# A change to a kernel

A Trainium2 kernel in raw Bass. Each change is traced through the code before it is run; then its result is given, and at the end why.

## The reference

~~~python
import numpy as np
import jax
import jax.numpy as jnp
def _softmax(x, axis=-1):
    return jax.nn.softmax(x, axis=axis)
def _gelu(x):
    return jax.nn.gelu(x, approximate=True)
def _silu(x):
    return jax.nn.silu(x)
def _sigmoid(x):
    return jax.nn.sigmoid(x)
def _layernorm(x, axis=-1, eps=1e-05):
    m = jnp.mean(x, axis=axis, keepdims=True)
    v = jnp.var(x, axis=axis, keepdims=True)
    return (x - m) / jnp.sqrt(v + eps)
def _scatter_add(tgt, idx, src, axis=0):
    return tgt.at[idx].add(src)
def _segment_sum(src, seg, n):
    return jax.ops.segment_sum(src, seg, n)
kernel_name = 'mk_adj_preln_d1_adj_r2_1dba7e'
def setup_inputs(seed: int=0):
    np.random.seed(seed)
    _w = jnp.asarray
    def _rec_inputs():
        import jax
        import jax.numpy as jnp
        _gk = jax.random.key(seed)
        x = -0.0002928 + 1 * jax.random.normal(jax.random.fold_in(_gk, 1), (4096, 256), jnp.float32)
        _a = jax.random.bernoulli(jax.random.fold_in(_gk, 2), 0.000488281, (4096, 4096))
        _a = jnp.logical_or(_a, jnp.swapaxes(_a, -1, -2))
        _a = jnp.logical_or(_a, jnp.eye(4096, dtype=bool))
        _af = _a.astype(jnp.float32)
        _af = _af * jax.random.uniform(jax.random.fold_in(_gk, 3), (4096, 4096), jnp.float32, 0.05, 1)
        adj = _af
        return (x, adj)
    x, adj = _rec_inputs()
    def _L0_gnn_setup():
        import jax, jax.numpy as jnp
        import numpy as np
        N = 4096
        DIN = 256
        DOUT = 256
        key = jax.random.key(seed)
        k1, k2, k3 = jax.random.split(key, 3)
        x = jax.random.normal(k1, (N, DIN), dtype=jnp.float32)
        adj = jax.random.uniform(k2, (N, N), dtype=jnp.float32)
        W = jax.random.normal(k3, (DIN, DOUT), dtype=jnp.float32) * (1.0 / np.sqrt(DIN))
        b = jnp.zeros((DOUT,), dtype=jnp.float32)
        return {'x': x, 'adj': adj, 'W': W, 'b': b}
    _L0_gnn_all = _L0_gnn_setup()
    _L0_gnn_in = {k: v for k, v in _L0_gnn_all.items() if k in ('W', 'b')}
    del _L0_gnn_all
    return {'x': x, 'adj': adj, 'L0_gnn_W': _L0_gnn_in['W'], 'L0_gnn_b': _L0_gnn_in['b']}
def reference(x, adj, L0_gnn_W, L0_gnn_b):
    import jax
    import jax.numpy as jnp
    def _L0_gnn_ref(x, adj, W, b):
        import jax, jax.numpy as jnp
        import numpy as np
        N = 4096
        DIN = 256
        DOUT = 256
        rowsum = adj.sum(axis=1)
        d_inv_sqrt = jnp.where(rowsum > 0, rowsum ** (-0.5), 0.0)
        normalized_adj = d_inv_sqrt[:, None] * adj * d_inv_sqrt[None, :]
        support = normalized_adj @ x
        out = support @ W + b
        return jax.nn.relu(out)
    h = jnp.maximum(_layernorm(x, axis=-1), 0.0)
    x = x + _L0_gnn_ref(h, adj, L0_gnn_W, L0_gnn_b)
    return x
_drawn_inputs = setup_inputs
def setup_inputs(seed=0):
    import zlib
    import numpy as np
    out = dict(_drawn_inputs(seed))
    spreads = {'L0_gnn_b': (0.0, 0.1)}
    factors = {}
    for name, (base, spread) in spreads.items():
        noise = np.random.default_rng([zlib.crc32(name.encode()), seed]).standard_normal(out[name].shape)
        drawn = base * np.exp(spread * noise) if base else spread * noise
        out[name] = jnp.asarray(drawn.astype(out[name].dtype))
    for name, factor in factors.items():
        out[name] = (out[name] * factor).astype(out[name].dtype)
    return out
~~~

## The kernel

This version passes the check below.

~~~python
from contextlib import ExitStack
import numpy as np
import concourse.bass as bass
from concourse import mybir
ALU = mybir.AluOpType
ACT = mybir.ActivationFunctionType
F32 = mybir.dt.float32
F32R = mybir.dt.float32r
P = 128
DMA = 16
EPS = 1e-5
TINY = float(np.finfo(np.float32).tiny)
PW = 512
BW = PW // P
SW = 4
SLOT_PANELS = 1
TILES = SW * SLOT_PANELS
def at_least(eng, sem, value):
    if value > 0:
        eng.wait_ge(sem, value)
def build(nc, x, adj, adj_t, w, b, out):
    N, D = adj.shape[0], w.shape[0]
    NB = N // P
    NP = N // PW
    FD = D // P
    HALF = N // 2
    STEPS = NB // SW
    LAST = STEPS - 1
    SLOTS = NP // SLOT_PANELS
    NATS = 2 * SW // SLOTS
    HELD = 2
    LN = 4
    LA = 4
    RING = 2
    ROT = 2
    MOVED = NP - HELD
    adj_rows = adj.rearrange("(j p) (c k) -> j c p k", p=P, k=HALF)
    with ExitStack() as ctx:
        def sb(name, shape, dt=F32):
            return ctx.enter_context(nc.sbuf_tensor(name, shape, dt))
        def ps(name, shape):
            return ctx.enter_context(nc.psum_tensor(name, shape, F32))
        def sem(name):
            return ctx.enter_context(nc.semaphore(name))
        w_sb = sb("w_sb", [P, FD, D])
        b_sb = sb("b_sb", [P, D])
        minus_half = sb("minus_half", [P, BW])
        stats = sb("stats", [P, BW, 6])
        mean2 = sb("mean2", [P, BW])
        mean_dif = sb("mean_dif", [P, BW])
        mean_dif2 = sb("mean_dif2", [P, BW])
        m2 = sb("m2", [P, BW])
        m2_eps = sb("m2_eps", [P, BW])
        var = sb("var", [P, BW])
        minus_mean = sb("minus_mean", [P, NB])
        rstd = sb("rstd", [P, NB])
        part = sb("part", [P, NB, 2])
        row_sum = sb("row_sum", [P, NB])
        row_safe = sb("row_safe", [P, NB])
        row_pos = sb("row_pos", [P, NB])
        row_pow = sb("row_pow", [P, NB])
        d = sb("d", [P, NB])
        s = sb("s", [P, NB])
        h = [sb(f"h{e}", [P, BW, D]) for e in range(2)]
        G = sb("G", [P, NB, 2, D], F32R)
        acc = sb("acc", [P, NP, FD, PW])
        nat = [sb(f"nat{e}", [P, HALF]) for e in range(LN)]
        at = [sb(f"at{e}", [P, TILES, PW]) for e in range(LA)]
        hi = [sb(f"hi{e}", [P, TILES, PW], F32R) for e in range(RING)]
        lo = [sb(f"lo{e}", [P, TILES, PW], F32R) for e in range(RING)]
        x_out = [nat[e][:, 0:BW * D].rearrange("p (t f) -> p t f", f=D) for e in range(LN)]
        result = [nat[e][:, BW * D:2 * BW * D].rearrange("p (t f) -> p t f", f=D) for e in range(LN)]
        held = [ps(f"held{e}", [P, FD, PW]) for e in range(HELD)]
        moved = [ps(f"moved{e}", [P, FD, PW]) for e in range(ROT)]
        x_landed = [sem(f"x_landed{e}") for e in range(2)]
        w_landed = sem("w_landed")
        b_landed = sem("b_landed")
        nat_landed = [sem(f"nat_landed{e}") for e in range(LN)]
        at_landed = [sem(f"at_landed{e}") for e in range(LA)]
        x_out_landed = [sem(f"x_out_landed{e}") for e in range(LN)]
        consts_made = sem("consts_made")
        stats_made = sem("stats_made")
        rstd_ready = sem("rstd_ready")
        h_ready = sem("h_ready")
        nat_summed = sem("nat_summed")
        s_ready = sem("s_ready")
        G_hi_made = sem("G_hi_made")
        G_ready = sem("G_ready")
        hi_ready = sem("hi_ready")
        lo_ready = sem("lo_ready")
        panel_done = sem("panel_done")
        taken = sem("taken")
        total_ready = sem("total_ready")
        w_done = sem("w_done")
        scaled = sem("scaled")
        out_ready = sem("out_ready")
        stored = [sem(f"stored{e}") for e in range(LN)]
        pool_step = sem("pool_step")
        block = ctx.enter_context(nc.Block())
        def nats_after(k, q):
            m = 2 * SW * (k + 1) + q * NATS
            return range(m, m + NATS) if k < LAST else range(0)
        def fresh_x(k):
            return k * SW // BW if k * SW % BW == 0 else None
        def slot_done(g):
            return SLOT_PANELS * (g + 1)
        @block.sync
        def _(sp):
            def load_x(c):
                at_least(sp, G_ready, BW * (c - 1))
                sp.dma_start(h[c % 2][:, :, :], x[c]).then_inc(x_landed[c % 2], DMA)
            def load_nat(m):
                at_least(sp, nat_summed, m - LN + 1)
                sp.dma_start(nat[m % LN][:, :], adj_rows[m // 2, m % 2]).then_inc(nat_landed[m % LN], DMA)
            def load_slot(g):
                at_least(sp, lo_ready, g - LA + 1)
                sp.dma_start(at[g % LA][:, :, :], adj_t[g]).then_inc(at_landed[g % LA], DMA)
            load_x(0)
            for m in range(2 * SW):
                load_nat(m)
            for k in range(STEPS):
                if k < LAST and fresh_x(k + 1) is not None:
                    load_x(fresh_x(k + 1))
                if k == LAST:
                    sp.dma_start(w_sb[:, :, :], w.rearrange("(f p) n -> p f n", p=P)).then_inc(w_landed, DMA)
                    sp.dma_start(b_sb[:, :], b.partition_broadcast(P)).then_inc(b_landed, DMA)
                for q in range(SLOTS):
                    load_slot(SLOTS * k + q)
                    for m in nats_after(k, q):
                        load_nat(m)
            sp.wait_ge(nat_summed, 2 * NB)
            for i in range(LN):
                sp.dma_start(x_out[i], x[i]).then_inc(x_out_landed[i], DMA)
            for i in range(NP):
                sp.wait_ge(out_ready, i + 1)
                sp.dma_start(out[i], x_out[i % LN]).then_inc(stored[i % LN], DMA)
                if i + LN < NP:
                    sp.wait_ge(stored[i % LN], DMA)
                    sp.dma_start(x_out[i % LN], x[i + LN]).then_inc(x_out_landed[i % LN], DMA)
            for e in range(LN):
                sp.wait_ge(stored[e], DMA * (NP // LN))
        @block.scalar
        def _(act):
            def sum_nat(m):
                act.wait_ge(nat_landed[m % LN], DMA * (m // LN + 1))
                nc.scalar.activation(nat[m % LN][:, :], nat[m % LN][:, :], ACT.Copy,
                                     accum_out=part[:, m // 2, m % 2:m % 2 + 1]).then_inc(nat_summed, 1)
            def round_slot(g):
                act.wait_ge(at_landed[g % LA], DMA * (g // LA + 1))
                at_least(act, panel_done, slot_done(g - RING))
                nc.scalar.copy(hi[g % RING][:, :, :], at[g % LA][:, :, :]).then_inc(hi_ready, 1)
            def centre(j):
                own = h[j // BW % 2][:, j % BW, :]
                act.wait_ge(rstd_ready, j // BW + 1)
                nc.scalar.activation(own, own, ACT.Relu, bias=minus_mean[:, j:j + 1]).then_inc(h_ready, 1)
            for j in range(SW):
                for c in range(2):
                    sum_nat(2 * j + c)
                centre(j)
            for k in range(STEPS):
                for q in range(SLOTS):
                    round_slot(SLOTS * k + q)
                    for m in nats_after(k, q):
                        sum_nat(m)
                        if m % 2:
                            centre(m // 2)
        @block.gpsimd
        def _(pool):
            step = [0]
            def then(ins):
                step[0] += 1
                ins.then_inc(pool_step, 1)
                pool.wait_ge(pool_step, step[0])
            then(nc.gpsimd.memset(minus_half[:, :], -0.5))
            def moments(c):
                tiles = slice(c * BW, (c + 1) * BW)
                pool.wait_ge(stats_made, BW * (c + 1))
                then(nc.gpsimd.tensor_tensor(out=mean2[:, :], in0=stats[:, :, 1], in1=stats[:, :, 4], op=ALU.add))
                nc.gpsimd.tensor_scalar(minus_mean[:, tiles], mean2[:, :], -0.5, None, ALU.mult)
                then(nc.gpsimd.tensor_tensor(out=mean_dif[:, :], in0=stats[:, :, 1], in1=stats[:, :, 4],
                                             op=ALU.subtract))
                nc.gpsimd.tensor_tensor(out=m2[:, :], in0=stats[:, :, 2], in1=stats[:, :, 5], op=ALU.add)
                then(nc.gpsimd.tensor_tensor(out=mean_dif2[:, :], in0=mean_dif[:, :], in1=mean_dif[:, :],
                                             op=ALU.mult))
                nc.gpsimd.tensor_scalar(m2_eps[:, :], m2[:, :], 1.0 / D, EPS, ALU.mult, ALU.add)
                then(nc.gpsimd.tensor_scalar(mean_dif2[:, :], mean_dif2[:, :], 0.25, None, ALU.mult))
                then(nc.gpsimd.tensor_tensor(out=var[:, :], in0=mean_dif2[:, :], in1=m2_eps[:, :], op=ALU.add))
                nc.gpsimd.tensor_tensor(out=rstd[:, tiles], in0=var[:, :], in1=minus_half[:, :],
                                        op=ALU.pow).then_inc(rstd_ready, 1)
            def scale_of(j):
                one = slice(j, j + 1)
                pool.wait_ge(nat_summed, 2 * (j + 1))
                then(nc.gpsimd.tensor_tensor(out=row_sum[:, one], in0=part[:, j, 0:1], in1=part[:, j, 1:2],
                                             op=ALU.add))
                nc.gpsimd.tensor_scalar(row_pos[:, one], row_sum[:, one], 0.0, None, ALU.is_gt)
                then(nc.gpsimd.tensor_scalar(row_safe[:, one], row_sum[:, one], TINY, None, ALU.max))
                then(nc.gpsimd.tensor_tensor(out=row_pow[:, one], in0=row_safe[:, one], in1=minus_half[:, 0:1],
                                             op=ALU.pow))
                then(nc.gpsimd.tensor_tensor(out=d[:, one], in0=row_pow[:, one], in1=row_pos[:, one], op=ALU.mult))
                pool.wait_ge(rstd_ready, j // BW + 1)
                nc.gpsimd.tensor_tensor(out=s[:, one], in0=d[:, one], in1=rstd[:, one],
                                        op=ALU.mult).then_inc(s_ready, 1)
            for k in range(STEPS):
                if fresh_x(k) is not None:
                    moments(fresh_x(k))
                for j in range(SW * k, SW * (k + 1)):
                    scale_of(j)
        @block.vector
        def _(dve):
            def take_stats(c):
                dve.wait_ge(x_landed[c % 2], DMA * (c // 2 + 1))
                at_least(dve, rstd_ready, c)
                for t in range(BW):
                    nc.vector.bn_stats(stats[:, t, :], h[c % 2][:, t, :]).then_inc(stats_made, 1)
            def make_G(j):
                own = h[j // BW % 2][:, j % BW, :]
                dve.wait_ge(h_ready, j + 1)
                dve.wait_ge(s_ready, j + 1)
                nc.vector.tensor_scalar(G[:, j, 0, :], own, s[:, j:j + 1], None, ALU.mult).then_inc(G_hi_made, 1)
                dve.wait_ge(G_hi_made, j + 1)
                nc.vector.scalar_tensor_tensor(out=G[:, j, 1, :], in0=own, scalar=s[:, j:j + 1],
                                               in1=G[:, j, 0, :].bitcast(F32), op0=ALU.mult,
                                               op1=ALU.subtract).then_inc(G_ready, 1)
            def subtract(g):
                dve.wait_ge(hi_ready, g + 1)
                at_least(dve, panel_done, slot_done(g - RING))
                nc.vector.tensor_tensor(out=lo[g % RING][:, :, :], in0=at[g % LA][:, :, :],
                                        in1=hi[g % RING][:, :, :].bitcast(F32),
                                        op=ALU.subtract).then_inc(lo_ready, 1)
            def gather(k, i):
                n = MOVED * k + i - HELD
                dve.wait_ge(panel_done, NP * k + i + 1)
                if k == 0:
                    nc.vector.tensor_copy(acc[:, i, :, :], moved[n % ROT][:, :, :]).then_inc(taken, 1)
                else:
                    dve.wait_ge(taken, n - MOVED + 1)
                    nc.vector.tensor_tensor(out=acc[:, i, :, :], in0=moved[n % ROT][:, :, :], in1=acc[:, i, :, :],
                                            op=ALU.add).then_inc(taken, 1)
            def take_held(i):
                dve.wait_ge(panel_done, NP * LAST + i + 1)
                nc.vector.tensor_copy(acc[:, i, :, :], held[i][:, :, :]).then_inc(total_ready, 1)
            def finish(i):
                e = i % LN
                half = BW // 2
                for a in range(2):
                    dve.wait_ge(w_done, 2 * i + a + 1)
                    for t in range(half):
                        tile = half * a + t
                        nc.vector.scalar_tensor_tensor(
                            out=result[e][:, tile, :], in0=held[i % HELD][:, a, t * D:(t + 1) * D],
                            scalar=d[:, BW * i + tile:BW * i + tile + 1], in1=b_sb[:, :], op0=ALU.mult,
                            op1=ALU.add).then_inc(scaled, 1)
                dve.wait_ge(scaled, BW * (i + 1))
                dve.wait_ge(x_out_landed[e], DMA * (i // LN + 1))
                nc.vector.scalar_tensor_tensor(out=x_out[e], in0=result[e], scalar=0.0, in1=x_out[e], op0=ALU.max,
                                               op1=ALU.add).then_inc(out_ready, 1)
            take_stats(0)
            for j in range(SW):
                make_G(j)
            subtract(0)
            subtract(1)
            for k in range(LAST):
                fresh = fresh_x(k + 1)
                for q in range(SLOTS):
                    g = SLOTS * k + q
                    if fresh is not None and q == 0:
                        take_stats(fresh)
                    for i in range(SLOT_PANELS * q, SLOT_PANELS * (q + 1)):
                        if i >= HELD:
                            gather(k, i)
                    if q == SLOTS - 1:
                        for m in nats_after(k, q):
                            if m % 2:
                                make_G(m // 2)
                    subtract(g + 2)
                    if q < SLOTS - 1:
                        for m in nats_after(k, q):
                            if m % 2:
                                make_G(m // 2)
            dve.wait_ge(b_landed, DMA)
            for i in range(NP):
                if i < HELD:
                    take_held(i)
                else:
                    gather(LAST, i)
                g = SLOTS * LAST + i // SLOT_PANELS
                if i % SLOT_PANELS == SLOT_PANELS - 1 and g + 2 < SLOTS * STEPS:
                    subtract(g + 2)
                if i >= 1:
                    finish(i - 1)
            finish(NP - 1)
        @block.tensor
        def _(pe):
            def multiply(k, i):
                g = SLOTS * k + i // SLOT_PANELS
                if i < HELD:
                    into = held[i]
                else:
                    n = MOVED * k + i - HELD
                    into = moved[n % ROT]
                    at_least(pe, taken, n - ROT + 1)
                pe.wait_ge(hi_ready, g + 1)
                pe.wait_ge(lo_ready, g + 1)
                for c in range(SW):
                    j = SW * k + c
                    t = i % SLOT_PANELS * SW + c
                    if i == 0:
                        pe.wait_ge(G_ready, j + 1)
                    begins = c == 0 and (i >= HELD or k == 0)
                    ends = c == SW - 1 and (i >= HELD or k == LAST)
                    for f in range(FD):
                        big, small = (G[:, j, a, f * P:(f + 1) * P] for a in range(2))
                        nc.tensor.matmul(into[:, f, :], big, hi[g % RING][:, t, :], start=begins, stop=False)
                        nc.tensor.matmul(into[:, f, :], big, lo[g % RING][:, t, :], start=False, stop=False)
                        mm = nc.tensor.matmul(into[:, f, :], small, hi[g % RING][:, t, :], start=False, stop=ends)
                mm.then_inc(panel_done, 1)
            def project(i):
                half = BW // 2
                pe.wait_ge(total_ready, min(i + 1, HELD))
                at_least(pe, taken, MOVED * LAST + i - HELD + 1 if i >= HELD else 0)
                at_least(pe, scaled, BW * (i - HELD + 1))
                for a in range(2):
                    for t in range(half):
                        tile = half * a + t
                        for f in range(FD):
                            mm = nc.tensor.matmul(held[i % HELD][:, a, t * D:(t + 1) * D],
                                                  acc[:, i, f, tile * P:(tile + 1) * P], w_sb[:, f, :],
                                                  start=(f == 0), stop=(f == FD - 1))
                    mm.then_inc(w_done, 1)
            for k in range(LAST):
                for i in range(NP):
                    multiply(k, i)
            pe.wait_ge(w_landed, DMA)
            for i in range(NP):
                multiply(LAST, i)
                if i >= 1:
                    project(i - 1)
            project(NP - 1)
def kernel(**inputs):
    import concourse.bacc as bacc
    from concourse.bass_utils import run_bass_kernel_spmd
    x, adj, w, b = (np.asarray(inputs[name]) for name in ("x", "adj", "L0_gnn_W", "L0_gnn_b"))
    n, dim = x.shape
    panels = n // PW
    arrays = {
        "in_x": np.ascontiguousarray(x.reshape(panels, BW, P, dim).transpose(0, 2, 1, 3)),
        "in_adj": np.ascontiguousarray(adj),
        "in_adj_t": np.ascontiguousarray(
            adj.reshape(panels // SLOT_PANELS, SLOT_PANELS, PW, n // (SW * P), SW, P).transpose(3, 0, 5, 1, 4, 2)
        ).reshape(-1, P, TILES, PW),
        "in_w": np.ascontiguousarray(w),
        "in_b": np.ascontiguousarray(b),
    }
    nc = bacc.Bacc("TRN2", target_bir_lowering=False, num_devices=1)
    args = [nc.dram_tensor(name, a.shape, mybir.dt.from_np(a.dtype), kind="ExternalInput").ap()
            for name, a in arrays.items()]
    out = nc.dram_tensor("out", arrays["in_x"].shape, F32, kind="ExternalOutput").ap()
    build(nc, *args, out)
    r = run_bass_kernel_spmd(nc, [arrays], core_ids=[0])
    return np.ascontiguousarray(np.asarray(r.results[0]["out"]).transpose(0, 2, 1, 3)).reshape(n, dim)
~~~

## The check

Each version is built for the chip and then run in the instruction-level simulator with its race detector on. The run must end, and the outputs must be finite and agree with the reference within bounds. A version can fail by a data race, a semaphore race, a deadlock, NaN or inf, wrong values, a read of memory that it has not written, or a refusal by the build. The simulator fills memory that was never written with NaN and refuses most reads of bytes that still belong to an earlier tile.

## Change 1, to the kernel above

~~~diff
--- before.py
+++ after.py
@@ -29,9 +29,9 @@
     SLOTS = NP // SLOT_PANELS
     NATS = 2 * SW // SLOTS
     HELD = 2
-    LN = 4
-    LA = 4
-    RING = 2
+    LN = 3
+    LA = 3
+    RING = 3
     ROT = 2
     MOVED = NP - HELD
     adj_rows = adj.rearrange("(j p) (c k) -> j c p k", p=P, k=HALF)
@@ -135,10 +135,10 @@
                 sp.wait_ge(out_ready, i + 1)
                 sp.dma_start(out[i], x_out[i % LN]).then_inc(stored[i % LN], DMA)
                 if i + LN < NP:
-                    sp.wait_ge(stored[i % LN], DMA)
+                    sp.wait_ge(stored[i % LN], DMA * (i // LN + 1))
                     sp.dma_start(x_out[i % LN], x[i + LN]).then_inc(x_out_landed[i % LN], DMA)
             for e in range(LN):
-                sp.wait_ge(stored[e], DMA * (NP // LN))
+                sp.wait_ge(stored[e], DMA * len(range(e, NP, LN)))
         @block.scalar
         def _(act):
             def sum_nat(m):
~~~

### Trace

1. The hunks in order.
 - Constants: `LN` 4→3 resizes lists `nat`, `x_out`, `result`, `nat_landed`, `x_out_landed`, `stored`; `LA` 4→3 resizes `at`, `at_landed`; `RING` 2→3 resizes `hi`, `lo`.
 - Store loop: the wait on `stored[i % LN]` becomes `DMA * (i // LN + 1)`.
 - Final wait: `DMA * len(range(e, NP, LN))` replaces `DMA * (NP // LN)`.

 Values: NB=32, NP=8, STEPS=8, LAST=7, SLOTS=8, NATS=1, 64 slots.

2. Space. Each `nat`, `at`, `hi` and `lo` buffer is 8192 bytes per partition. The count was 4+4+2+2=12 and is now 3+3+3+3=12, so SBUF use is unchanged. PSUM is untouched.

3. Rings `hi`/`lo`. Does a write overtake a matmul read? `round_slot(g)` and `subtract(g)` wait for `slot_done(g - RING)` = g-2 on `panel_done`. For g=3 that is 1, so panel 0, the last reader of entry 0, is done. For g=63 it is 61, so panel 60 is done, and 63%3 = 60%3 = 0. Negative values skip the wait for g=0..2. Closed.

4. Ring `nat`. `load_nat(m)` waits `nat_summed` ≥ m-2, so sum m-3 is finished. For m=3 the value is 1, for m=63 it is 61. The landed count `DMA * (m // LN + 1)` gives 32 at m=3, the second load of entry 0. Closed by those lines.

5. Ring `at`. `load_slot(g)` waits `lo_ready` ≥ g - LA + 1 = g-2, so subtraction g-3 has finished. It waited for `hi_ready`, so the ScalarE read is covered as well. Memory safety holds. The wait is now one subtraction later relative to the load than with LA=4, so progress needs its own check in the steady loop and the tail.

6. Progress in a middle step, k=3, g=24..31. At g=24 VectorE runs `take_stats(4)`, then `subtract(26)`. Slot 26 was loaded once `lo_ready` reached 24, that is after `subtract(23)`, earlier on the queue. At q=7 `make_G` precedes `subtract(33)`; it needs the sum of m=39, which follows `round_slot(31)`, needing slot 31 (`lo_ready` 29) and panel 28. Both are already produced. No cycle here.

7. Tail stores. With three entries, i=0..4 reload: the waits are 16,16,16,32,32, matching one store per earlier visit. The final counts are 3, 3 and 2 stores, so 48, 48 and 32. `x_out_landed[e]` at i=3 waits 32, at i=6 waits 48. These counts agree.

8. `result` overlaps bytes that ScalarE wrote. `finish(0)` writes it before `x_out_landed`. `make_G(31)` waited for `s_ready` 32, which GpSimd gives only after `nat_summed` 64. Closed.

9. Tail progress: what must happen before the first `x_out` load? The sync queue runs `load_slot(56)`..`load_slot(63)` in the last step, then `sp.wait_ge(nat_summed, 2 * NB)`, then `sp.dma_start(x_out[i], x[i])`. `load_slot(63)` waits `lo_ready` ≥ 63-3+1 = 61, which counts `subtract(60)`.

10. Where is `subtract(60)` on VectorE? In the last loop, g = 56 + i and the call is `subtract(g + 2)`, so subtraction 60 is at i=2. The queue is:
 - i=0: `take_held(0)`, `subtract(58)`;
 - i=1: `take_held(1)`, `subtract(59)`, `finish(0)`;
 - i=2: `gather(7, 2)`, `subtract(60)`, `finish(1)`.

 `finish(0)` contains `dve.wait_ge(x_out_landed[e], DMA * (i // LN + 1))`, here `x_out_landed[0]` ≥ 16. Only the sync queue raises that, after `load_slot(63)`.

11. The cycle: VectorE in `finish(0)` waits for the `x_out[0]` load; the sync queue sits before it at `load_slot(63)`, waiting for `lo_ready` 61; the count stands at 60 because `subtract(60)` is behind `finish(0)`. Could another increment help? `lo_ready` is raised only in `subtract`, once per call, and `x_out_landed[0]` only by sync. Nothing breaks it. With LA=4 the wait was 60, satisfied by `subtract(59)`, which sits just ahead of `finish(0)`; this explains the earlier pass.

12. Does anything fail earlier? Up to that point steps 3–6 and 8 show ordered accesses and matched counts. `finish(0)` itself gets as far as its `x_out_landed` wait: `project(0)` needs `total_ready` 1, panel 57 and `w_landed`, all reachable.

13. Weighing: the buffers and the store counts are consistent, but the shallower `at` ring puts a circular wait between the sync queue and VectorE in the last step. Both queues are in program order, so it is met on every schedule. The forecast is a hang before any output is stored.

Verdict before the run: it deadlocks (chance of passing: 2 in 100).

### Result

The version deadlocked.

~~~text
DeadlockException: Deadlock detected!
simulate(): machine quiescent with 6 timeline(s) still parked — deadlock:
  Core 0: SP waits for DVE, DVE waits for SP.
  Core 0: SP is stuck at I-317 (DMACopy, kernel.py:117): lo_ready (Sem122) is 60 and must be >= 61. DVE I-1767 (TensorTensor, kernel.py:227) would add 1, but comes 4 instructions after I-1761, where DVE is stuck; 3 more instructions would add to it.
  Core 0: DVE is stuck at I-1761 (TensorScalarPtr, kernel.py:255): x_out_landed0 (Sem110) is 0 and must be >= 16. SP I-319 (DMACopy, kernel.py:133) would add 16, but comes 1 instruction after I-317, where SP is stuck; 2 more instructions would add to it.
  Core 0: ACT is stuck at I-732 (EventSemaphore, just before kernel.py:151): at_landed0 (Sem107) is 336 and must be >= 352. SP I-317 (DMACopy, kernel.py:117) would add 16, but SP is stuck at it.
  Core 0: PL is stuck at I-3698 (EventSemaphore, just after kernel.py:201): barrier_Pool_Activation_PE_DVE_SP_gather (Sem96) is 0 and must be >= 4. ACT I-3689 (Drain, just after kernel.py:151) would add 1, but comes 3 instructions after I-732, where ACT is stuck; 3 more instructions would add to it.
  Core 0: PE is stuck at I-3512 (EventSemaphore, just before kernel.py:326): taken (Sem124) is 42 and must be >= 43. DVE I-1764 (TensorTensor, kernel.py:237) would add 1, but comes 2 instructions after I-1761, where DVE is stuck; 5 more instructions would add to it.
~~~

## Trying a fix

Steps 9 to 11 found this fault. SP stands at `load_slot(63)` with `lo_ready` 60 of 61; the missing increment, `subtract(60)`, is behind `finish(0)`, where DVE waits for `x_out_landed0` at 0 of 16. `LA = 3` set it off; `finish(0)` must follow `subtract(60)`.

~~~diff
--- before.py
+++ after.py
@@ -287,6 +287,7 @@
                 if i % SLOT_PANELS == SLOT_PANELS - 1 and g + 2 < SLOTS * STEPS:
                     subtract(g + 2)
-                if i >= 1:
-                    finish(i - 1)
+                if i >= 2:
+                    finish(i - 2)
+            finish(NP - 2)
             finish(NP - 1)
         @block.tensor
~~~

At i=2 `subtract(60)` now precedes `finish(0)`, so `load_slot(63)` and the `x_out` loads can go out. The risk is a new cycle with PE: `gather(LAST, i)` needs `multiply(LAST, i)`, queued behind `project(i - 2)`, which needs `finish(i - 4)`; that one is issued at i-2. `project(7)` needs `finish(5)`, issued at i=7 before the last two. Buffers and counts are unchanged, so a pass is expected. Chance of passing: 95 in 100.

The patched version passed the check.

The run confirms that the cycle is gone and the store loop runs to its end; the patched version was not run on a chip. The patch cures the fault and keeps change 1 whole. It gives up slack: each `finish` up to panel 5 comes one panel later, nearer the `project` that needs it. "`finish(0)` must follow `subtract(60)`" is too strong: the `x_out` loads could instead go ahead of `load_slot(63)`, after the `nat_summed` wait.

## Why change 1 failed

The rule comes from the code: each queue stops at its unmet wait, and every remaining increment of either semaphore stands behind the other queue's wait. The deeper `at` ring protected these lines, since the last load then counted only subtractions ahead of `finish(0)`. A chip would hang too (not run); the Trainium skill's page on hangs lists an unsatisfiable set of semaphore waits as a usual cause.

The trace in hindsight. The forecast was right, and steps 9 to 11 decided it. One side remark is false. Step 3 says "Negative values skip the wait for g=0..2"; `slot_done(g - RING)` gives -2, -1 and 0, so at g=2 the value is zero, skipped because `at_least` tests `value > 0`. Its conclusion stands. The rings and store counts that steps 3 to 8 closed are settled only as far as the simulator goes: the patched version keeps them and runs through.

To carry over. When a load ring is made shallower, recompute the last load's wait and count how many of its increments the consumer queue makes before that consumer first waits for something issued later on the loading queue.
